# A change to a kernel

A Trainium2 kernel in raw Bass. Each change is traced through the code before it is run; then its result is given, and at the end why.

## The inputs

From the reference program:

~~~python
kernel_name = 'mk_macaron_d1_jaxref_r8_9aa959'
~~~

The reference program's inputs, by name, type and shape:

~~~text
L0_attn_x: float32 [8, 512, 128]
L0_attn_w_q: float32 [128, 128]
L0_attn_w_k: float32 [128, 32]
L0_attn_w_v: float32 [128, 32]
L0_attn_w_o: float32 [128, 128]
L0_ffn_ln1_w: float32 [128]
L0_ffn_ln1_b: float32 [128]
L0_ffn_w_qkv: float32 [128, 384]
L0_ffn_w_proj: float32 [128, 128]
L0_ffn_ln2_w: float32 [128]
L0_ffn_ln2_b: float32 [128]
L0_ffn_gate_w: float32 [128, 8]
L0_ffn_gate_b: float32 [8]
L0_ffn_w1: float32 [8, 128, 512]
L0_ffn_w2: float32 [8, 512, 128]
~~~

## The kernel

This version passes the check below. Parts that the changes do not touch are left out, as marked.

~~~python
from collections import namedtuple
from contextlib import ExitStack
import numpy as np
import concourse.bass as bass
from concourse import mybir
F32 = mybir.dt.float32
F32R = mybir.dt.float32r
U32 = mybir.dt.uint32
ALU = mybir.AluOpType
ACT = mybir.ActivationFunctionType
AX = mybir.AxisListType
P = 128
B, S, D = 8, 512, 128
H, HD = 16, 8
QT = S // P
NT = B * QT
G, J = 4, 4
NG = B * G
KV = 4
E, HID = 8, 512
HT = HID // P
V1 = HD + 1
NBLK = NT + E
EPS = 1e-5
SCALE = float(1.0 / np.sqrt(HD))
MROW = 32
PAIRS = J // 2
KSLOT = PAIRS * S
TILE = 64
ROWS = 4 * HD
VCOLS = G * QT * J * V1
STORES = 16 * 2
def wait(eng, sem, value):
    if isinstance(value, int) and value <= 0:
        return
    eng.wait_ge(sem, value)
def batches(eng, body):
    for b in range(B):
        body(b)
def cols(tile, start, n):
    return tile[:, bass.ds(start, n)]
class Core:
    pass
def sems(ctx, nc, tag, names):
    handles, fields, values = [], [], []
    for entry in names.split():
        name, _, n = entry.partition(":")
        new = [nc.alloc_semaphore(name=f"{tag}_{name}{i}") for i in range(int(n or 1))]
        handles += new
        fields.append(name)
        values.append(new if n else new[0])
    def clear():
        nc.clear_and_free_semaphores(handles)
        nc.all_engine_barrier()
    ctx.callback(clear)
    return namedtuple("Sems", fields)(*values)
def layer_norm(dve, c, s, value, src, dst, var_ready, std_ready, count):
    nc = c.nc
    dve.sem_inc(s.held, 1)
    for t in range(QT):
        ins = nc.vector.bn_stats(c.stats[:, t, :], src(t))
    ins.then_inc(s.ln, 1)
    dve.wait_ge(s.ln, value + 1)
    dve.sem_inc(s.held, 1)
    for t in range(QT):
        ins = nc.vector.bn_aggr(c.moments[:, t, :], c.stats[:, t, :])
    ins.then_inc(s.ln, 1)
    dve.wait_ge(s.ln, value + 2)
    nc.vector.tensor_scalar(c.vareps[:, :], c.moments[:, :, 1], EPS, None, ALU.add).then_inc(var_ready, 1)
    dve.wait_ge(std_ready, count + 1)
    nc.vector.reciprocal(c.rstd[:, :], c.std[:, :]).then_inc(s.ln, 1)
    dve.wait_ge(s.ln, value + 3)
    for t in range(QT):
        ins = nc.vector.tensor_scalar(dst(t), src(t), c.moments[:, t, 0:1], c.rstd[:, t:t + 1],
                                      ALU.subtract, ALU.mult)
    ins.then_inc(s.ln, 1)
    dve.wait_ge(s.ln, value + 4)
def square_root(act, c, var_ready, std_ready, count):
    act.wait_ge(var_ready, count + 1)
    c.nc.scalar.activation(c.std[:, :], c.vareps[:, :], ACT.Sqrt).then_inc(std_ready, 1)
def setup(nc, c, a):
    with ExitStack() as ctx:
        s = sems(ctx, nc, "set", "weights x zeroed swapped spread")
        block = ctx.enter_context(nc.Block())
        @block.sync
        def _(sp):
            loads = [
                (c.wqk[:, :], a["w_qk"]), (c.wv_ffn[:, :], a["w_v_ffn"]),
                (c.ln[:, 0:1], a["ln1_w"].rearrange("(p o) -> p o", o=1)),
                (c.ln[:, 1:2], a["ln1_b"].rearrange("(p o) -> p o", o=1)),
                (c.ln[:, 2:3], a["ln2_w"].rearrange("(p o) -> p o", o=1)),
                (c.ln[:, 3:4], a["ln2_b"].rearrange("(p o) -> p o", o=1)),
            ]
            late = [
                (c.wproj[:, :], a["w_proj"]),
                (c.wqk_mid[:, :], a["w_qk_mid"]), (c.wqk_rot[:, :], a["w_qk_rot"]),
                (c.wv[:, :], a["w_v"]), (c.wo[:, :], a["w_o"]),
                (c.gate_w[:, :], a["gate_w"]), (c.cos[:, :], a["cos"]), (c.sin[:, :], a["sin"]),
                (c.gate_b[:, :], a["gate_b"].rearrange("(o e) -> o e", o=1).broadcast_to((P, E))),
                (c.w1[:, :].rearrange("p (e n) -> p e n", e=E), a["w1"].rearrange("e p n -> p e n")),
                (c.w2[:, :].rearrange("p (g n) -> p g n", g=E * HT), a["w2"].rearrange("e (k p) n -> p (e k) n", p=P)),
            ]
            c.late_loads = len(late) + NBLK // 8
            for b in range(B):
                sp.dma_start(cols(c.X, b * S, S).rearrange("p (t d) -> p t d", t=QT),
                             a["x"][b].rearrange("(t p) d -> p t d", p=P)).then_inc(s.x, 16)
            for dst, src in loads:
                sp.dma_start(dst, src).then_inc(s.weights, 16)
            for dst, src in late:
                sp.dma_start(dst, src).then_inc(c.late, 16)
            sp.wait_ge(s.zeroed, 1)
            for k in range(NBLK // 8):
                sp.dma_start(c.sorted_x[k * 8 * P:(k + 1) * 8 * P, :].rearrange("(p r) d -> p (r d)", p=P),
                             c.N[:, 0:8 * D]).then_inc(c.late, 16)
            sp.wait_ge(s.x, 16 * B)
        @block.gpsimd
        def _(pool):
            nc.gpsimd.memset(c.ident[:, :], 0.0)
            nc.gpsimd.memset(c.upper[:, :], 1.0)
            nc.gpsimd.memset(c.ones[:, :], 1.0).then_inc(s.spread, 1)
            pool.wait_ge(s.spread, 1)
            nc.gpsimd.affine_select(out=c.ident[:, :], in_=c.ident[:, :], compare_op=ALU.not_equal, fill=1.0,
                                    base=0, pattern=[[-1, P]], channel_multiplier=1)
            nc.gpsimd.affine_select(out=c.upper[:, :], in_=c.upper[:, :], compare_op=ALU.is_gt, fill=0.0,
                                    base=0, pattern=[[1, P]], channel_multiplier=-1)
            nc.gpsimd.iota(c.blocks_i[:, :], pattern=[[1, NBLK]], base=0, channel_multiplier=0)
            nc.gpsimd.iota(c.thresh_i[:, :], pattern=[[P, NT]], base=0, channel_multiplier=0)
            nc.gpsimd.iota(c.down_i[:, :], pattern=[[-1, E]], base=E, channel_multiplier=0).then_inc(s.spread, 1)
        @block.vector
        def _(dve):
            nc.vector.memset(c.N[:, 0:8 * D], 0.0).then_inc(s.zeroed, 1)
            nc.vector.memset(c.reset[:, :], 1.0).then_inc(s.swapped, 1)
            nc.vector.memset(c.V[:, :], 1.0)
            nc.vector.memset(c.bank[7], 0.0)
            dve.wait_ge(s.swapped, 1)
            nc.vector.memset(c.reset[:, :].rearrange("p (e t) -> p e t", e=E)[:, :, 0:1], 0.0)
            dve.wait_ge(s.spread, 2)
            nc.vector.tensor_copy(c.blocks[:, :], c.blocks_i[:, :])
            nc.vector.tensor_copy(c.thresh[:, :], c.thresh_i[:, :])
            nc.vector.tensor_copy(c.down[:, :], c.down_i[:, :])
            dve.wait_ge(s.weights, 16 * 6)
def gather_outputs(pool, c, b, gathered):
    for t in range(QT * b, QT * (b + 1)):
        pool.indirect_dma_start(
            c.N[:, t * D:(t + 1) * D], None,
            c.sorted_y[:, :], bass.IndirectOffsetOnAxis(ap=c.pos[:, t:t + 1], axis=0)).then_inc(gathered, 16)
def combine(dve, c, s, b, gathered, count):
    dve.wait_ge(gathered, count)
    n, y, x = (cols(v, b * S, S) for v in (c.N, c.Y, c.X))
    c.nc.vector.tensor_tensor(n, n, y, ALU.add).then_inc(s.summed, 1)
    dve.wait_ge(s.summed, b + 1)
    c.nc.vector.scalar_tensor_tensor(out=x, in0=n, scalar=0.5, in1=x, op0=ALU.mult, op1=ALU.add)\
        .then_inc(s.combined, 1)
def project(nc, c, stage, ffn, gather):
    norms = 2 if ffn else 1
    with ExitStack() as ctx:
        s = sems(ctx, nc, f"p{stage}", "ln held var std transposed zT qk_ready v_ready "
                 "hi lo v_staged stored:2 rot gathered summed combined rings")
        block = ctx.enter_context(nc.Block())
        w = c.work
        n_sb, zT = w[:, 0:512], w[:, 512:1024]
        hi = [w[:, 1024:1536], w[:, 1536:2048]]
        lo = [w[:, 2048:2560], w[:, 2560:3072]]
        rot = [w[:, 3072:3584], w[:, 3584:4096]]
        rot2 = [w[:, 4096:4608], w[:, 4608:5120]]
        T, qkp, vp, swp = c.bank[0], [c.bank[1], c.bank[2]], c.bank[3], [c.bank[4], c.bank[5]]
        if ffn:
            wts = [c.wqk[:, 0:D], c.wqk[:, D:2 * D]]
            wv, nv = c.wv_ffn[:, :], D
# ... lines 170 to 172 left out
        wsw = [c.wqk_rot[:, 0:D], c.wqk_rot[:, D:2 * D]]
        @block.gpsimd
        def _(pool):
            if gather:
                for b in range(B):
                    gather_outputs(pool, c, b, s.gathered)
                    pool.wait_ge(s.gathered, 16 * QT * (b + 1))
            if stage == 0:
                nc.gpsimd.memset(c.Q[:, :].bitcast(F32), 0.0)
                nc.gpsimd.memset(c.K0[:, :].bitcast(F32), 0.0)
                nc.gpsimd.memset(c.K[:, :].bitcast(F32), 0.0).then_inc(s.rings, 1)
                pool.wait_ge(s.rings, 1)
                for tile in range(2):
                    r = TILE * tile + ROWS
                    nc.gpsimd.memset(c.K[r:r + 2, :].bitcast(F32), -1.0)
        @block.vector
        def _(dve):
            def norm(b):
                if gather:
                    combine(dve, c, s, b, s.gathered, 16 * QT * (b + 1))
                    dve.wait_ge(s.combined, b + 1)
                if ffn:
                    layer_norm(dve, c, s, b * 8, lambda t: cols(c.X, b * S + t * D, D),
                               lambda t: cols(c.Y, b * S + t * D, D), s.var, s.std, 2 * b)
                    wait(dve, s.transposed, b)
                    layer_norm(dve, c, s, b * 8 + 4, lambda t: cols(c.Y, b * S + t * D, D),
                               lambda t: n_sb[:, t * D:(t + 1) * D], s.var, s.std, 2 * b + 1)
                else:
                    wait(dve, s.transposed, b)
                    layer_norm(dve, c, s, b * 4, lambda t: cols(c.X, b * S + t * D, D),
                               lambda t: n_sb[:, t * D:(t + 1) * D], s.var, s.std, b)
            def low_parts(b):
                if not ffn:
                    for i in range(2):
                        dve.wait_ge(s.qk_ready, 2 * b + i + 1)
                        wait(dve, s.lo, 2 * b)
                        nc.vector.tensor_tensor(rot[i], qkp[i], c.cos[:, :], ALU.mult)
                        nc.vector.tensor_tensor(rot2[i], swp[i], c.sin[:, :], ALU.mult).then_inc(s.rot, 1)
                    for i in range(2):
                        dve.wait_ge(s.rot, 4 * b + i + 1)
                        nc.vector.tensor_tensor(rot[i], rot[i], rot2[i], ALU.add).then_inc(s.rot, 1)
                for i in range(2):
                    dve.wait_ge(s.hi, 2 * b + i + 1)
                    wait(dve, s.stored[i], STORES * b)
                    full = qkp[i] if ffn else rot[i]
                    nc.vector.tensor_tensor(lo[i].bitcast(F32R), full, hi[i], ALU.subtract).then_inc(s.lo, 1)
            norm(0)
            for b in range(B):
                if b + 1 < B:
                    norm(b + 1)
                low_parts(b)
        @block.scalar
        def _(act):
            def roots(b):
                for k in range(norms):
                    square_root(act, c, s.var, s.std, norms * b + k)
            def evacuate(b):
                act.wait_ge(s.transposed, b + 1)
                wait(act, s.v_ready, b)
                if ffn:
                    nc.scalar.activation(zT, T[:, :], ACT.Identity, bias=c.ln[:, 1:2],
                                         scale=c.ln[:, 0:1]).then_inc(s.zT, 1)
                else:
                    nc.scalar.activation(zT, T[:, :], ACT.Copy).then_inc(s.zT, 1)
                if b + 1 < B:
                    roots(b + 1)
                for i in range(2):
                    wait(act, s.stored[i], STORES * b)
                    if ffn:
                        act.wait_ge(s.qk_ready, 2 * b + i + 1)
                        full = qkp[i]
                    else:
                        act.wait_ge(s.rot, 4 * b + i + 3)
                        full = rot[i]
                    nc.scalar.activation(hi[i].bitcast(F32R), full, ACT.Copy).then_inc(s.hi, 1)
                act.wait_ge(s.v_ready, b + 1)
                vs = cols(c.V, b * VCOLS, VCOLS).rearrange("p (g k j e) -> p g k j e", g=G, k=QT, j=J)
                for t in range(QT):
                    src = vp[:, t * P:t * P + nv]
                    if ffn:
                        src = src.rearrange("p (g j d) -> p g j d", g=G, j=J)
                    else:
                        src = src.rearrange("p (g j d) -> p g j d", g=G, j=1).broadcast_to((P, G, J, HD))
                    nc.scalar.activation(vs[:, :, t, :, 0:HD], src, ACT.Copy).then_inc(s.v_staged, 1)
            roots(0)
            for b in range(B):
                evacuate(b)
        @block.tensor
        def _(pe):
            def body(b):
                pe.wait_ge(s.ln, b * 4 * norms + 4 * norms)
                wait(pe, s.zT, b)
                for t in range(QT):
                    ins = nc.tensor.transpose(T[:, t * P:(t + 1) * P], n_sb[:, t * D:(t + 1) * D], c.ident[:, :])
                ins.then_inc(s.transposed, 1)
                pe.wait_ge(s.zT, b + 1)
                wait(pe, s.lo, 2 * b)
                for i in range(2):
                    if not ffn:
                        nc.tensor.matmul(swp[i], wsw[i], zT, start=True, stop=True)
                    nc.tensor.matmul(qkp[i], wts[i], zT, start=True, stop=True).then_inc(s.qk_ready, 1)
                wait(pe, s.v_staged, b * QT)
                for t in range(QT):
                    ins = nc.tensor.matmul(vp[:, t * P:t * P + nv], zT[:, t * P:(t + 1) * P], wv, start=True, stop=True)
                ins.then_inc(s.v_ready, 1)
            batches(pe, body)
        @block.sync
        def _(sp):
            def store(scratch, b, part, src, done):
                sp.dma_start(scratch[b * G:(b + 1) * G, :, part, :, :].rearrange("g t d n -> (g t) (d n)"), src).then_inc(done, 16)
            def body(b):
                sp.wait_ge(s.hi, 2 * b + 1)
                store(c.q_scratch, b, 0, hi[0], s.stored[0])
                sp.wait_ge(s.hi, 2 * b + 2)
                store(c.k_scratch, b, 0, hi[1], s.stored[1])
                sp.wait_ge(s.lo, 2 * b + 1)
                store(c.q_scratch, b, 1, lo[0], s.stored[0])
                sp.wait_ge(s.lo, 2 * b + 2)
                store(c.k_scratch, b, 1, lo[1], s.stored[1])
            batches(sp, body)
            for i in range(2):
                sp.wait_ge(s.stored[i], STORES * B)
            if stage == 0:
                sp.wait_ge(c.late, 16 * c.late_loads)
RING = 4
EXPS = 3
AHEAD = 2
def ring_turns():
    turns = {}
    def turn(*name):
        turns[name] = len(turns)
    def maxima(n, qt):
        for j in range(J):
            turn("max", n, qt, j)
# ... lines 307 to 318 left out
    return turns
def attend(nc, c, stage, ffn):
    with ExitStack() as ctx:
        s = sems(ctx, nc, f"t{stage}", "filled freed first max_hi max_rows:4 q_loaded:4 k_loaded:4 "
# ... lines 323 to 333 left out
        def mcol(n, j, qt):
            return 16 * (n % 2) + 8 * (j % 2) + 4 * (j // 2) + qt
        @block.sync
        def _(sp):
            def load_q(n):
                wait(sp, s.scores, QT * J * (n - 3))
                g = n % G
                for tile in range(2):
                    for part in range(2):
                        r = TILE * tile + 2 * HD * part
                        src = c.q_scratch[n, tile, part, :, :].rearrange("(o d) n -> o d n", o=1).broadcast_to((2, HD, KSLOT))
                        sp.dma_start(c.Q[r:r + 2 * HD, g * KSLOT:(g + 1) * KSLOT].bitcast(F32),
                                     src).then_inc(s.q_loaded[g], 16)
            def rows_of_max(n):
                g = n % G
                if n:
                    sp.wait_ge(s.freed, turns["rows", n] + 1)
                else:
                    sp.wait_ge(s.first, 2)
                for i in range(2):
                    for tile in range(2):
                        r = TILE * tile + ROWS + i
                        sp.dma_start(c.Q[r:r + 1, g * KSLOT:(g + 1) * KSLOT].bitcast(F32).rearrange("o (a n) -> o a n", n=P),
                                     c.maxT[8 * tile:8 * tile + 8, (2 * (g % 2) + i) * P:(2 * (g % 2) + i + 1) * P].bitcast(F32))\
                            .then_inc(s.max_rows[g], 16)
            for n in range(3):
                load_q(n)
            rows_of_max(0)
            for n in range(NG):
                if n + 3 < NG:
                    load_q(n + 3)
                if n + 1 < NG:
                    rows_of_max(n + 1)
            for g in range(G):
                sp.wait_ge(s.max_rows[g], 64 * B)
        @block.gpsimd
        def _(pool):
            def load_k(n):
                wait(pool, s.scores, QT * J * (n - 3))
                g = n % G
                for tile in range(2):
                    src = c.k_scratch[n, tile, :, :, :].rearrange("(o h) d n -> o (h d) n", o=1).broadcast_to((2, 2 * HD, KSLOT))
                    for copy in (c.K0, c.K):
                        pool.dma_start(copy[TILE * tile:TILE * tile + ROWS, g * KSLOT:(g + 1) * KSLOT].bitcast(F32), src)\
                            .then_inc(s.k_loaded[g], 16)
            for n in range(NG):
                load_k(n)
# ... lines 381 to 451 left out
        @block.scalar
        def _(act):
            def copy_out(n):
                act.wait_ge(s.pv, 4 * n + 4)
                if n:
                    act.wait_ge(s.filled, turns["out", n - 1] + 1)
                nc.scalar.activation(c.outT[:, :], outp[:, :], ACT.Copy).then_inc(s.out_copied, 1)
            for n in range(NG):
                for kt in range(QT):
                    if kt == 1 and n:
                        copy_out(n - 1)
                    wait(act, s.pv, QT * n + kt - 3)
                    for j in range(J):
                        x = (n * QT + kt) * J + j
                        act.wait_ge(s.scores, x + 1)
                        nc.scalar.activation(prob[:, kt, j ^ 1, :], scp[x % EXPS][:, :], ACT.Exp,
                                             scale=SCALE).then_inc(s.probs, 1)
            copy_out(NG - 1)
        @block.vector
        def _(dve):
# ... lines 472 to 480 left out
            def split_max(n):
# ... lines 482 to 491 left out
                lo = c.maxT[:, (2 * (n % 2) + 1) * P:(2 * (n % 2) + 2) * P]
                nc.vector.tensor_copy(hi, bank[0:16, 0:P]).then_inc(s.max_hi, 1)
                dve.wait_ge(s.max_hi, n + 1)
                ins = nc.vector.tensor_tensor(lo, bank[0:16, 0:P], hi.bitcast(F32), ALU.subtract)
# ... lines 496 to 501 left out
            def normalise(n):
                u = turns["out", n]
                dve.wait_ge(s.filled, u + 1)
                turned = ring[u % RING].rearrange("p (t j r) -> p t j r", t=QT, j=J)
                rec = cols(c.recip, n % 2 * QT * J, QT * J).rearrange("p (t j) -> p t j", t=QT)
                nc.vector.reciprocal(rec, turned[:, :, :, HD]).then_inc(s.recip, 1)
                dve.wait_ge(s.recip, n + 1)
                dst = cols(c.N, n // G * S, S).rearrange("p (t g j d) -> p t g j d", t=QT, g=G, j=J)[:, :, n % G, :, :]
                nc.vector.tensor_tensor(dst, turned[:, :, :, 0:HD],
                                        rec.rearrange("p t (j o) -> p t j o", o=1).broadcast_to((P, QT, J, HD)),
                                        ALU.mult).then_inc(s.freed, 1)
            for n in range(AHEAD):
                for qt in range(QT):
# ... lines 515 to 525 left out
            normalise(NG - 1)
def finish_attention(nc, c, stage, ffn):
    with ExitStack() as ctx:
        s = sems(ctx, nc, f"o{stage}", "staged turned aT proj added ln held var std nT uT logit logged kept")
        block = ctx.enter_context(nc.Block())
        w = c.work
        a_sb, aT, n_sb, uT = w[:, 0:512], w[:, 512:1024], w[:, 1024:1536], w[:, 1536:2048]
        T, pp, T2, lp = c.bank[0], c.bank[1], c.bank[2], c.bank[3]
        weight = c.wproj if ffn else c.wo
        res = c.Y if ffn else c.X
        def ahead(eng, body):
            body(0, True)
            with eng.Fori(1, B - 1) as b:
                body(b, True)
            body(B - 1, False)
        @block.gpsimd
        def _(pool):
            def stage_in(b):
                wait(pool, s.turned, b)
                nc.gpsimd.tensor_copy(a_sb, cols(c.N, b * S, S)).then_inc(s.staged, 1)
            stage_in(0)
            stage_in(1)
            with pool.Fori(1, B - 1) as b:
                stage_in(b + 1)
        @block.tensor
        def _(pe):
            def project_out(b):
                pe.wait_ge(s.staged, b + 1)
                wait(pe, s.aT, b)
                for t in range(QT):
                    ins = nc.tensor.transpose(T[:, t * P:(t + 1) * P], a_sb[:, t * P:(t + 1) * P], c.ident[:, :])
                ins.then_inc(s.turned, 1)
                pe.wait_ge(s.aT, b + 1)
                wait(pe, s.added, b)
                for t in range(QT):
                    ins = nc.tensor.matmul(pp[:, t * P:(t + 1) * P], aT[:, t * P:(t + 1) * P], weight[:, :],
                                           start=True, stop=True)
                ins.then_inc(s.proj, 1)
            def gate(b):
                pe.wait_ge(s.ln, 4 * b + 4)
                wait(pe, s.uT, b)
                for t in range(QT):
                    ins = nc.tensor.transpose(T2[:, t * P:(t + 1) * P], n_sb[:, t * P:(t + 1) * P], c.ident[:, :])
                ins.then_inc(s.nT, 1)
                pe.wait_ge(s.uT, b + 1)
                wait(pe, s.logged, b)
                for t in range(QT):
                    ins = nc.tensor.matmul(lp[:, t * E:(t + 1) * E], uT[:, t * P:(t + 1) * P], c.gate_w[:, :],
                                           start=True, stop=True)
                ins.then_inc(s.logit, 1)
            def body(b, more):
                if more:
                    project_out(b + 1)
                if ffn:
                    gate(b)
            project_out(0)
            ahead(pe, body)
        @block.scalar
        def _(act):
            def copy_in(b):
                act.wait_ge(s.turned, b + 1)
                wait(act, s.proj, b)
                nc.scalar.activation(aT, T[:, :], ACT.Copy).then_inc(s.aT, 1)
            def body(b, more):
                if more:
                    copy_in(b + 1)
                if ffn:
                    square_root(act, c, s.var, s.std, b)
                    act.wait_ge(s.nT, b + 1)
                    wait(act, s.logit, b)
                    nc.scalar.activation(uT, T2[:, :], ACT.Identity, bias=c.ln[:, 3:4],
                                         scale=c.ln[:, 2:3]).then_inc(s.uT, 1)
                    nc.scalar.activation(cols(c.N, b * S, S), n_sb, ACT.Copy).then_inc(s.kept, 1)
            copy_in(0)
            ahead(act, body)
        @block.vector
        def _(dve):
            def add(b):
                dve.wait_ge(s.proj, b + 1)
                nc.vector.tensor_tensor(cols(res, b * S, S), pp[:, :], cols(res, b * S, S), ALU.add).then_inc(s.added, 1)
            def add_gate_bias(b):
                dve.wait_ge(s.logit, b + 1)
                nc.vector.tensor_tensor(
                    cols(c.logits, b * QT * E, QT * E).rearrange("p (t e) -> p t e", t=QT),
                    lp[:, 0:QT * E].rearrange("p (t e) -> p t e", t=QT),
                    c.gate_b[:, :].rearrange("p (o e) -> p o e", o=1).broadcast_to((P, QT, E)),
                    ALU.add).then_inc(s.logged, 1)
            def body(b, more):
                if ffn:
                    dve.wait_ge(s.added, b + 1)
                    wait(dve, s.nT, b)
                    wait(dve, s.kept, b)
                    layer_norm(dve, c, s, 4 * b, lambda t: cols(c.Y, b * S + t * D, D),
                               lambda t: n_sb[:, t * D:(t + 1) * D], s.var, s.std, b)
                if more:
                    add(b + 1)
                if ffn and not (isinstance(b, int) and b == 0):
                    add_gate_bias(b - 1)
            add(0)
            ahead(dve, body)
            if ffn:
                add_gate_bias(B - 1)
def route(nc, c, stage):
    with ExitStack() as ctx:
        s = sems(ctx, nc, f"r{stage}", "chain onehot counted positions scattered")
        block = ctx.enter_context(nc.Block())
        TE = NT * E
# ... lines 633 to 641 left out
        def te(x):
            return x.rearrange("p (t e) -> p t e", e=E)
        def et(x):
            return x.rearrange("p (e t) -> p e t", e=E)
        def inner(x, n):
            return x.rearrange("p (a o) -> p a o", o=1).broadcast_to((P, x.shape[1], n))
        def outer(x, n):
            return x.rearrange("p (o a) -> p o a", o=1).broadcast_to((P, n, x.shape[1]))
        @block.vector
        def _(dve):
            links = [0]
            def link(ins):
                links[0] += 1
                ins.then_inc(s.chain, 1)
                dve.wait_ge(s.chain, links[0])
            lg = te(c.logits[:, :])
            link(nc.vector.tensor_reduce(top, lg, AX.X, ALU.max))
# ... lines 659 to 685 left out
        def _(pe):
            pe.wait_ge(s.onehot, 1)
            nc.tensor.matmul(rank_ps[:, 0:TE], c.upper[:, :], onehot, start=True, stop=True).then_inc(s.counted, 1)
            nc.tensor.matmul(tot_ps[:, 0:TE], c.ones[:, :], onehot, start=True, stop=True).then_inc(s.counted, 1)
        @block.gpsimd
        def _(pool):
            pool.wait_ge(s.positions, 1)
            for t in range(NT):
                nc.gpsimd.indirect_dma_start(
                    c.sorted_x[:, :], bass.IndirectOffsetOnAxis(ap=c.pos[:, t:t + 1], axis=0),
                    c.N[:, t * D:(t + 1) * D], None).then_inc(s.scattered, 16)
            pool.wait_ge(s.scattered, 16 * NT)
def experts(nc, c, stage):
    with ExitStack() as ctx:
        s = sems(ctx, nc, f"e{stage}", "loaded:4 turned uT hidden gelu hidden_turned hT out out_copied stored:4")
# ... lines 701 to 705 left out
        uT = [w[:, 512:640], w[:, 640:768]]
# ... lines 707 to 709 left out
        Tp, hp, hTp, yp = [c.bank[0], c.bank[1]], [c.bank[2], c.bank[3]], [c.bank[4], c.bank[5]], [c.bank[6], c.bank[7]]
        def blocks(eng, step):
            for r in range(ring):
                step(r, r, 0)
# ... lines 714 to 719 left out
        def exists(i):
            return not isinstance(i, int) or i < NBLK
        @block.sync
        def _(sp):
            def load(i, r, k):
                wait(sp, s.turned, i - ring + 1)
                sp.dma_start(x_sb[r], c.sorted_x[bass.ds(i * P, P), :]).then_inc(s.loaded[r], 16)
            def step(i, r, k):
                if exists(i + 3):
                    load(i + 3, (r + 3) % ring, k)
            for i in range(3):
                load(i, i, 0)
            blocks(sp, step)
        @block.gpsimd
        def _(pool):
            def step(i, r, k):
                pool.wait_ge(s.out_copied, i + 1)
                pool.dma_start(c.sorted_y[bass.ds(i * P, P), :], y_sb[r]).then_inc(s.stored[r], 16)
            blocks(pool, step)
            for r in range(ring):
                pool.wait_ge(s.stored[r], 16 * NBLK // ring)
        @block.tensor
        def _(pe):
            def turn(i, r, k):
                pe.wait_ge(s.loaded[r], 16 * (k + 1))
                wait(pe, s.uT, i - 1)
                nc.tensor.transpose(Tp[r % 2][:, 0:P], x_sb[r], c.ident[:, :]).then_inc(s.turned, 1)
            def hidden(i, par, at):
                pe.wait_ge(s.uT, i + 1)
                wait(pe, s.gelu, i - 1)
                nc.tensor.matmul(hp[par][:, :], uT[par], cols(c.w1, at, HID), start=True, stop=True).then_inc(s.hidden, 1)
            def turn_hidden(i, par):
                pe.wait_ge(s.gelu, i + 1)
# ... lines 753 to 763 left out
            def expert(i):
                return pe.value_load(c.expert_at[0:1, bass.ds(i, 1)], min_val=0, max_val=(E - 1) * HID)
# ... lines 766 to 782 left out
        @block.scalar
        def _(act):
            def affine(i, par):
                act.wait_ge(s.turned, i + 1)
                wait(act, s.hidden, i - 1)
                nc.scalar.activation(uT[par], Tp[par][:, 0:P], ACT.Identity, bias=c.ln[:, 3:4],
                                     scale=c.ln[:, 2:3]).then_inc(s.uT, 1)
            def gelu(i, par):
                act.wait_ge(s.hidden, i + 1)
                wait(act, s.hidden_turned, i - 1)
                nc.scalar.activation(h_sb[par], hp[par][:, :], ACT.Gelu_apprx_tanh).then_inc(s.gelu, 1)
            def step(i, r, k):
                if exists(i + 2):
                    affine(i + 2, r % 2)
                if exists(i + 1):
                    gelu(i + 1, (r + 1) % 2)
            affine(0, 0)
            affine(1, 1)
            gelu(0, 0)
            blocks(act, step)
        @block.vector
        def _(dve):
            def step(i, r, k):
                dve.wait_ge(s.hidden_turned, i + 1)
                wait(dve, s.out, i - 1)
                nc.vector.tensor_copy(hT[r % 2], hTp[r % 2][:, :]).then_inc(s.hT, 1)
                dve.wait_ge(s.out, i + 1)
                wait(dve, s.stored[r], 16 * k)
                nc.vector.tensor_copy(y_sb[r], yp[r % 2][:, 0:D]).then_inc(s.out_copied, 1)
            blocks(dve, step)
def finish(nc, c, out):
    with ExitStack() as ctx:
        s = sems(ctx, nc, "fin", "gathered:8 summed combined stored")
        block = ctx.enter_context(nc.Block())
        @block.gpsimd
        def _(pool):
            for b in range(B):
                gather_outputs(pool, c, b, s.gathered[b])
        @block.vector
        def _(dve):
            for b in range(B):
                combine(dve, c, s, b, s.gathered[b], 16 * QT)
        @block.sync
        def _(sp):
            for b in range(B):
                sp.wait_ge(s.combined, b + 1)
                sp.dma_start(out[b].rearrange("(t p) d -> p t d", p=P),
                             cols(c.X, b * S, S).rearrange("p (t d) -> p t d", t=QT)).then_inc(s.stored, 16)
            sp.wait_ge(s.stored, 16 * B)
def build(nc, a, out):
    with ExitStack() as ctx:
        def sb(name, shape, dt=F32):
            return ctx.enter_context(nc.sbuf_tensor(name, shape, dt))
        c = Core()
        c.nc = nc
        c.late = ctx.enter_context(nc.semaphore("late"))
        c.X, c.Y, c.N = (sb(n, [P, B * S]) for n in ("X", "Y", "N"))
# ... lines 840 to 845 left out
        c.wqk_mid, c.wqk_rot, c.wv = sb("wqk_mid", [P, 2 * D]), sb("wqk_rot", [P, 2 * D]), sb("wv", [P, KV * HD])
        c.gate_w, c.gate_b, c.ln = sb("gate_w_sb", [P, E]), sb("gate_b_sb", [P, E]), sb("ln", [P, 4])
        c.cos, c.sin = sb("cos_sb", [P, S]), sb("sin_sb", [P, S])
        c.stats, c.moments = sb("stats", [P, QT, 6]), sb("moments", [P, QT, 2])
        c.vareps, c.std, c.rstd = sb("vareps", [P, QT]), sb("std", [P, QT]), sb("rstd", [P, QT])
        c.ident, c.upper, c.ones = sb("ident", [P, P]), sb("upper", [P, P]), sb("ones", [P, P])
        c.maxima = sb("maxima", [P, 32])
        c.maxT = sb("maxT", [16, 4 * P], F32R)
# ... lines 854 to 858 left out
        c.banks = banks = ctx.enter_context(nc.psum_tensor("banks", [P, 8 * 512], F32))
        c.bank = [banks[:, i * 512:(i + 1) * 512] for i in range(8)]
        c.q_scratch = nc.dram_tensor("q_scratch", [NG, 2, 2, HD, KSLOT], F32).ap()
        c.k_scratch = nc.dram_tensor("k_scratch", [NG, 2, 2, HD, KSLOT], F32).ap()
        c.sorted_x = nc.dram_tensor("sorted_x", [NBLK * P, D], F32).ap()
        c.sorted_y = nc.dram_tensor("sorted_y", [NBLK * P, D], F32).ap()
        setup(nc, c, a)
        for stage, ffn in enumerate((True, False, True)):
# ... lines 867 to 873 left out
def rope_tables():
    half = HD // 2
# ... lines 876 to 878 left out
    return (np.tile(np.concatenate([cos, cos]), (H, 1)), np.tile(np.concatenate([-sin, sin]), (H, 1)))
def by_tile(heads):
    return np.asarray(heads).reshape(G, PAIRS, 2, HD, -1).transpose(0, 2, 3, 1, 4).reshape(P, -1)
def kernel(**inputs):
# ... lines 883 to 894 left out
    def swapped(w):
        return w.reshape(D, H, 2, HD // 2)[:, :, ::-1, :].reshape(D, D)
    def columns(q, k):
        return np.ascontiguousarray(np.concatenate([by_tile(q.T).T, by_tile(k.T).T], axis=1))
# ... lines 899 to 906 left out
    for k, v in data.items():
        arrays[f"in_{k}"] = v
        args[k] = nc.dram_tensor(f"in_{k}", v.shape, mybir.dt.from_np(v.dtype), kind="ExternalInput").ap()
    out = nc.dram_tensor("out_x", (B, S, D), F32, kind="ExternalOutput").ap()
# ... lines 911 to 914 left out
~~~

## The check

Each version is built for the chip and then run in the instruction-level simulator with its race detector on. The run must end, and the outputs must be finite and agree with the reference within bounds. A version can fail by a data race, a semaphore race, a deadlock, NaN or inf, wrong values, a read of memory that it has not written, or a refusal by the build. The simulator fills memory that was never written with NaN and refuses most reads of bytes that still belong to an earlier tile.

## Change 1, to the kernel above

~~~diff
--- before.py
+++ after.py
@@ -54,30 +54,37 @@
         nc.all_engine_barrier()
     ctx.callback(clear)
     return namedtuple("Sems", fields)(*values)
-def layer_norm(dve, c, s, value, src, dst, var_ready, std_ready, count):
+def moments(dve, c, s, b, src):
     nc = c.nc
-    dve.sem_inc(s.held, 1)
+    stats, out = c.stats[:, b % 2, :, :], c.moments[:, b % 2, :, :]
     for t in range(QT):
-        ins = nc.vector.bn_stats(c.stats[:, t, :], src(t))
-    ins.then_inc(s.ln, 1)
-    dve.wait_ge(s.ln, value + 1)
-    dve.sem_inc(s.held, 1)
+        ins = nc.vector.bn_stats(stats[:, t, :], src[:, t * D:(t + 1) * D])
+    ins.then_inc(s.stats, 1)
+    dve.wait_ge(s.stats, b + 1)
+    wait(dve, s.normed, b - 1)
     for t in range(QT):
-        ins = nc.vector.bn_aggr(c.moments[:, t, :], c.stats[:, t, :])
-    ins.then_inc(s.ln, 1)
-    dve.wait_ge(s.ln, value + 2)
-    nc.vector.tensor_scalar(c.vareps[:, :], c.moments[:, :, 1], EPS, None, ALU.add).then_inc(var_ready, 1)
-    dve.wait_ge(std_ready, count + 1)
-    nc.vector.reciprocal(c.rstd[:, :], c.std[:, :]).then_inc(s.ln, 1)
-    dve.wait_ge(s.ln, value + 3)
-    for t in range(QT):
-        ins = nc.vector.tensor_scalar(dst(t), src(t), c.moments[:, t, 0:1], c.rstd[:, t:t + 1],
-                                      ALU.subtract, ALU.mult)
-    ins.then_inc(s.ln, 1)
-    dve.wait_ge(s.ln, value + 4)
-def square_root(act, c, var_ready, std_ready, count):
-    act.wait_ge(var_ready, count + 1)
-    c.nc.scalar.activation(c.std[:, :], c.vareps[:, :], ACT.Sqrt).then_inc(std_ready, 1)
+        ins = nc.vector.bn_aggr(out[:, t, :], stats[:, t, :])
+    ins.then_inc(s.moments, 1)
+def inverse_root(pool, link, c, value, out):
+    nc = c.nc
+    half, odd = c.root[:, 0:QT], c.root[:, QT:2 * QT]
+    link(nc.gpsimd.tensor_scalar(half, value, EPS, None, ALU.add))
+    link(nc.gpsimd.tensor_tensor(out, half, c.minus_half[:, :], ALU.pow))
+    link(nc.gpsimd.tensor_tensor(odd, out, out, ALU.mult))
+    link(nc.gpsimd.tensor_tensor(odd, odd, half, ALU.mult))
+    link(nc.gpsimd.tensor_scalar(odd, odd, -0.5, 1.5, ALU.mult, ALU.add))
+    link(nc.gpsimd.tensor_tensor(out, out, odd, ALU.mult))
+def chain(eng, sem):
+    count = [0]
+    def link(ins):
+        count[0] += 1
+        ins.then_inc(sem, 1)
+        eng.wait_ge(sem, count[0])
+    return link
+def by_token(x):
+    return x.rearrange("p (t d) -> p t d", t=QT)
+def each(x):
+    return x.rearrange("p (t o) -> p t o", o=1).broadcast_to((P, QT, D))
 def setup(nc, c, a):
     with ExitStack() as ctx:
         s = sems(ctx, nc, "set", "weights x zeroed swapped spread")
@@ -152,18 +159,17 @@
     c.nc.vector.scalar_tensor_tensor(out=x, in0=n, scalar=0.5, in1=x, op0=ALU.mult, op1=ALU.add)\
         .then_inc(s.combined, 1)
 def project(nc, c, stage, ffn, gather):
-    norms = 2 if ffn else 1
     with ExitStack() as ctx:
-        s = sems(ctx, nc, f"p{stage}", "ln held var std transposed zT qk_ready v_ready "
+        s = sems(ctx, nc, f"p{stage}", "stats moments normed steps transposed zT qk_ready v_ready "
                  "hi lo v_staged stored:2 rot gathered summed combined rings")
         block = ctx.enter_context(nc.Block())
         w = c.work
-        n_sb, zT = w[:, 0:512], w[:, 512:1024]
+        n_sb, zT = [w[:, 0:512], w[:, 5120:5632]], w[:, 512:1024]
         hi = [w[:, 1024:1536], w[:, 1536:2048]]
         lo = [w[:, 2048:2560], w[:, 2560:3072]]
         rot = [w[:, 3072:3584], w[:, 3584:4096]]
         rot2 = [w[:, 4096:4608], w[:, 4608:5120]]
-        T, qkp, vp, swp = c.bank[0], [c.bank[1], c.bank[2]], c.bank[3], [c.bank[4], c.bank[5]]
+        T, qkp, vp, swp = [c.bank[0], c.bank[6]], [c.bank[1], c.bank[2]], [c.bank[3], c.bank[7]], [c.bank[4], c.bank[5]]
         if ffn:
             wts = [c.wqk[:, 0:D], c.wqk[:, D:2 * D]]
             wv, nv = c.wv_ffn[:, :], D
@@ -173,10 +179,33 @@
         wsw = [c.wqk_rot[:, 0:D], c.wqk_rot[:, D:2 * D]]
         @block.gpsimd
         def _(pool):
+            link = chain(pool, s.steps)
+            r, both = c.rstd[:, 0:QT], c.rstd[:, QT:2 * QT]
+            def norm(b):
+                pool.wait_ge(s.moments, b + 1)
+                mean, var = c.moments[:, b % 2, :, 0], c.moments[:, b % 2, :, 1]
+                x, y, n = by_token(cols(c.X, b * S, S)), by_token(cols(c.Y, b * S, S)), by_token(n_sb[b % 2])
+                inverse_root(pool, link, c, var, r)
+                wait(pool, s.transposed, b - 1)
+                link(nc.gpsimd.tensor_tensor(n, x, each(mean), ALU.subtract))
+                if ffn:
+                    link(nc.gpsimd.tensor_tensor(y, n, each(r), ALU.mult))
+                    link(nc.gpsimd.tensor_tensor(both, r, r, ALU.mult))
+                    link(nc.gpsimd.tensor_tensor(both, both, var, ALU.mult))
+                    inverse_root(pool, link, c, both, r)
+                    nc.gpsimd.tensor_tensor(n, y, each(r), ALU.mult).then_inc(s.normed, 1)
+                else:
+                    nc.gpsimd.tensor_tensor(n, n, each(r), ALU.mult).then_inc(s.normed, 1)
+                pool.wait_ge(s.normed, b + 1)
+            if stage == 0:
+                link(nc.gpsimd.memset(c.minus_half[:, :], -0.5))
             if gather:
-                for b in range(B):
-                    gather_outputs(pool, c, b, s.gathered)
-                    pool.wait_ge(s.gathered, 16 * QT * (b + 1))
+                gather_outputs(pool, c, 0, s.gathered)
+                gather_outputs(pool, c, 1, s.gathered)
+            for b in range(B):
+                if gather and b + 2 < B:
+                    gather_outputs(pool, c, b + 2, s.gathered)
+                norm(b)
             if stage == 0:
                 nc.gpsimd.memset(c.Q[:, :].bitcast(F32), 0.0)
                 nc.gpsimd.memset(c.K0[:, :].bitcast(F32), 0.0)
@@ -191,16 +220,7 @@
                 if gather:
                     combine(dve, c, s, b, s.gathered, 16 * QT * (b + 1))
                     dve.wait_ge(s.combined, b + 1)
-                if ffn:
-                    layer_norm(dve, c, s, b * 8, lambda t: cols(c.X, b * S + t * D, D),
-                               lambda t: cols(c.Y, b * S + t * D, D), s.var, s.std, 2 * b)
-                    wait(dve, s.transposed, b)
-                    layer_norm(dve, c, s, b * 8 + 4, lambda t: cols(c.Y, b * S + t * D, D),
-                               lambda t: n_sb[:, t * D:(t + 1) * D], s.var, s.std, 2 * b + 1)
-                else:
-                    wait(dve, s.transposed, b)
-                    layer_norm(dve, c, s, b * 4, lambda t: cols(c.X, b * S + t * D, D),
-                               lambda t: n_sb[:, t * D:(t + 1) * D], s.var, s.std, b)
+                moments(dve, c, s, b, cols(c.X, b * S, S))
             def low_parts(b):
                 if not ffn:
                     for i in range(2):
@@ -223,19 +243,14 @@
                 low_parts(b)
         @block.scalar
         def _(act):
-            def roots(b):
-                for k in range(norms):
-                    square_root(act, c, s.var, s.std, norms * b + k)
             def evacuate(b):
                 act.wait_ge(s.transposed, b + 1)
                 wait(act, s.v_ready, b)
                 if ffn:
-                    nc.scalar.activation(zT, T[:, :], ACT.Identity, bias=c.ln[:, 1:2],
+                    nc.scalar.activation(zT, T[b % 2][:, :], ACT.Identity, bias=c.ln[:, 1:2],
                                          scale=c.ln[:, 0:1]).then_inc(s.zT, 1)
                 else:
-                    nc.scalar.activation(zT, T[:, :], ACT.Copy).then_inc(s.zT, 1)
-                if b + 1 < B:
-                    roots(b + 1)
+                    nc.scalar.activation(zT, T[b % 2][:, :], ACT.Copy).then_inc(s.zT, 1)
                 for i in range(2):
                     wait(act, s.stored[i], STORES * b)
                     if ffn:
@@ -248,33 +263,36 @@
                 act.wait_ge(s.v_ready, b + 1)
                 vs = cols(c.V, b * VCOLS, VCOLS).rearrange("p (g k j e) -> p g k j e", g=G, k=QT, j=J)
                 for t in range(QT):
-                    src = vp[:, t * P:t * P + nv]
+                    src = vp[b % 2][:, t * P:t * P + nv]
                     if ffn:
                         src = src.rearrange("p (g j d) -> p g j d", g=G, j=J)
                     else:
                         src = src.rearrange("p (g j d) -> p g j d", g=G, j=1).broadcast_to((P, G, J, HD))
                     nc.scalar.activation(vs[:, :, t, :, 0:HD], src, ACT.Copy).then_inc(s.v_staged, 1)
-            roots(0)
             for b in range(B):
                 evacuate(b)
         @block.tensor
         def _(pe):
+            def turn(b):
+                pe.wait_ge(s.normed, b + 1)
+                wait(pe, s.zT, b - 1)
+                for t in range(QT):
+                    ins = nc.tensor.transpose(T[b % 2][:, t * P:(t + 1) * P], n_sb[b % 2][:, t * D:(t + 1) * D], c.ident[:, :])
+                ins.then_inc(s.transposed, 1)
             def body(b):
-                pe.wait_ge(s.ln, b * 4 * norms + 4 * norms)
-                wait(pe, s.zT, b)
-                for t in range(QT):
-                    ins = nc.tensor.transpose(T[:, t * P:(t + 1) * P], n_sb[:, t * D:(t + 1) * D], c.ident[:, :])
-                ins.then_inc(s.transposed, 1)
+                if b + 1 < B:
+                    turn(b + 1)
                 pe.wait_ge(s.zT, b + 1)
                 wait(pe, s.lo, 2 * b)
                 for i in range(2):
                     if not ffn:
                         nc.tensor.matmul(swp[i], wsw[i], zT, start=True, stop=True)
                     nc.tensor.matmul(qkp[i], wts[i], zT, start=True, stop=True).then_inc(s.qk_ready, 1)
-                wait(pe, s.v_staged, b * QT)
+                wait(pe, s.v_staged, (b - 1) * QT)
                 for t in range(QT):
-                    ins = nc.tensor.matmul(vp[:, t * P:t * P + nv], zT[:, t * P:(t + 1) * P], wv, start=True, stop=True)
+                    ins = nc.tensor.matmul(vp[b % 2][:, t * P:t * P + nv], zT[:, t * P:(t + 1) * P], wv, start=True, stop=True)
                 ins.then_inc(s.v_ready, 1)
+            turn(0)
             batches(pe, body)
         @block.sync
         def _(sp):
@@ -526,104 +544,108 @@
             normalise(NG - 1)
 def finish_attention(nc, c, stage, ffn):
     with ExitStack() as ctx:
-        s = sems(ctx, nc, f"o{stage}", "staged turned aT proj added ln held var std nT uT logit logged kept")
+        s = sems(ctx, nc, f"o{stage}", "turned aT proj added stats moments normed steps nT uT logit logged")
         block = ctx.enter_context(nc.Block())
         w = c.work
-        a_sb, aT, n_sb, uT = w[:, 0:512], w[:, 512:1024], w[:, 1024:1536], w[:, 1536:2048]
-        T, pp, T2, lp = c.bank[0], c.bank[1], c.bank[2], c.bank[3]
+        aT, uT = [w[:, 0:512], w[:, 512:1024]], [w[:, 1024:1536], w[:, 1536:2048]]
+        T, pp, T2, lp = c.bank[0:2], c.bank[2:4], c.bank[4:6], c.bank[6:8]
         weight = c.wproj if ffn else c.wo
         res = c.Y if ffn else c.X
-        def ahead(eng, body):
-            body(0, True)
-            with eng.Fori(1, B - 1) as b:
-                body(b, True)
-            body(B - 1, False)
         @block.gpsimd
         def _(pool):
-            def stage_in(b):
-                wait(pool, s.turned, b)
-                nc.gpsimd.tensor_copy(a_sb, cols(c.N, b * S, S)).then_inc(s.staged, 1)
-            stage_in(0)
-            stage_in(1)
-            with pool.Fori(1, B - 1) as b:
-                stage_in(b + 1)
+            link = chain(pool, s.steps)
+            r = c.rstd[:, 0:QT]
+            def norm(b):
+                pool.wait_ge(s.moments, b + 1)
+                mean, var = c.moments[:, b % 2, :, 0], c.moments[:, b % 2, :, 1]
+                y, n = by_token(cols(c.Y, b * S, S)), by_token(cols(c.N, b * S, S))
+                inverse_root(pool, link, c, var, r)
+                link(nc.gpsimd.tensor_tensor(n, y, each(mean), ALU.subtract))
+                nc.gpsimd.tensor_tensor(n, n, each(r), ALU.mult).then_inc(s.normed, 1)
+                pool.wait_ge(s.normed, b + 1)
+            if ffn:
+                for b in range(B):
+                    norm(b)
         @block.tensor
         def _(pe):
+            def turn(b):
+                wait(pe, s.aT, b - 1)
+                for t in range(QT):
+                    ins = nc.tensor.transpose(T[b % 2][:, t * P:(t + 1) * P], c.N[:, b * S + t * P:b * S + (t + 1) * P], c.ident[:, :])
+                ins.then_inc(s.turned, 1)
             def project_out(b):
-                pe.wait_ge(s.staged, b + 1)
-                wait(pe, s.aT, b)
+                pe.wait_ge(s.aT, b + 1)
+                wait(pe, s.added, b - 1)
                 for t in range(QT):
-                    ins = nc.tensor.transpose(T[:, t * P:(t + 1) * P], a_sb[:, t * P:(t + 1) * P], c.ident[:, :])
-                ins.then_inc(s.turned, 1)
-                pe.wait_ge(s.aT, b + 1)
-                wait(pe, s.added, b)
-                for t in range(QT):
-                    ins = nc.tensor.matmul(pp[:, t * P:(t + 1) * P], aT[:, t * P:(t + 1) * P], weight[:, :],
+                    ins = nc.tensor.matmul(pp[b % 2][:, t * P:(t + 1) * P], aT[b % 2][:, t * P:(t + 1) * P], weight[:, :],
                                            start=True, stop=True)
                 ins.then_inc(s.proj, 1)
+            def turn_normed(b):
+                pe.wait_ge(s.normed, b + 1)
+                wait(pe, s.uT, b - 1)
+                for t in range(QT):
+                    ins = nc.tensor.transpose(T2[b % 2][:, t * P:(t + 1) * P], c.N[:, b * S + t * P:b * S + (t + 1) * P], c.ident[:, :])
+                ins.then_inc(s.nT, 1)
             def gate(b):
-                pe.wait_ge(s.ln, 4 * b + 4)
-                wait(pe, s.uT, b)
+                pe.wait_ge(s.uT, b + 1)
+                wait(pe, s.logged, b - 1)
                 for t in range(QT):
-                    ins = nc.tensor.transpose(T2[:, t * P:(t + 1) * P], n_sb[:, t * P:(t + 1) * P], c.ident[:, :])
-                ins.then_inc(s.nT, 1)
-                pe.wait_ge(s.uT, b + 1)
-                wait(pe, s.logged, b)
-                for t in range(QT):
-                    ins = nc.tensor.matmul(lp[:, t * E:(t + 1) * E], uT[:, t * P:(t + 1) * P], c.gate_w[:, :],
+                    ins = nc.tensor.matmul(lp[b % 2][:, t * E:(t + 1) * E], uT[b % 2][:, t * P:(t + 1) * P], c.gate_w[:, :],
                                            start=True, stop=True)
                 ins.then_inc(s.logit, 1)
-            def body(b, more):
-                if more:
-                    project_out(b + 1)
-                if ffn:
-                    gate(b)
-            project_out(0)
-            ahead(pe, body)
+            turn(0)
+            for b in range(B):
+                if b + 1 < B:
+                    turn(b + 1)
+                project_out(b)
+                if ffn and b:
+                    turn_normed(b - 1)
+                if ffn and b > 1:
+                    gate(b - 2)
+            if ffn:
+                turn_normed(B - 1)
+                gate(B - 2)
+                gate(B - 1)
         @block.scalar
         def _(act):
             def copy_in(b):
                 act.wait_ge(s.turned, b + 1)
-                wait(act, s.proj, b)
-                nc.scalar.activation(aT, T[:, :], ACT.Copy).then_inc(s.aT, 1)
-            def body(b, more):
-                if more:
+                wait(act, s.proj, b - 1)
+                nc.scalar.activation(aT[b % 2], T[b % 2][:, :], ACT.Copy).then_inc(s.aT, 1)
+            def affine(b):
+                act.wait_ge(s.nT, b + 1)
+                wait(act, s.logit, b - 1)
+                nc.scalar.activation(uT[b % 2], T2[b % 2][:, :], ACT.Identity, bias=c.ln[:, 3:4],
+                                     scale=c.ln[:, 2:3]).then_inc(s.uT, 1)
+            copy_in(0)
+            for b in range(B):
+                if b + 1 < B:
                     copy_in(b + 1)
-                if ffn:
-                    square_root(act, c, s.var, s.std, b)
-                    act.wait_ge(s.nT, b + 1)
-                    wait(act, s.logit, b)
-                    nc.scalar.activation(uT, T2[:, :], ACT.Identity, bias=c.ln[:, 3:4],
-                                         scale=c.ln[:, 2:3]).then_inc(s.uT, 1)
-                    nc.scalar.activation(cols(c.N, b * S, S), n_sb, ACT.Copy).then_inc(s.kept, 1)
-            copy_in(0)
-            ahead(act, body)
+                if ffn and b:
+                    affine(b - 1)
+            if ffn:
+                affine(B - 1)
         @block.vector
         def _(dve):
             def add(b):
                 dve.wait_ge(s.proj, b + 1)
-                nc.vector.tensor_tensor(cols(res, b * S, S), pp[:, :], cols(res, b * S, S), ALU.add).then_inc(s.added, 1)
+                nc.vector.tensor_tensor(cols(res, b * S, S), pp[b % 2][:, :], cols(res, b * S, S), ALU.add).then_inc(s.added, 1)
+                dve.wait_ge(s.added, b + 1)
             def add_gate_bias(b):
                 dve.wait_ge(s.logit, b + 1)
                 nc.vector.tensor_tensor(
                     cols(c.logits, b * QT * E, QT * E).rearrange("p (t e) -> p t e", t=QT),
-                    lp[:, 0:QT * E].rearrange("p (t e) -> p t e", t=QT),
+                    lp[b % 2][:, 0:QT * E].rearrange("p (t e) -> p t e", t=QT),
                     c.gate_b[:, :].rearrange("p (o e) -> p o e", o=1).broadcast_to((P, QT, E)),
                     ALU.add).then_inc(s.logged, 1)
-            def body(b, more):
+            for b in range(B):
+                add(b)
                 if ffn:
-                    dve.wait_ge(s.added, b + 1)
-                    wait(dve, s.nT, b)
-                    wait(dve, s.kept, b)
-                    layer_norm(dve, c, s, 4 * b, lambda t: cols(c.Y, b * S + t * D, D),
-                               lambda t: n_sb[:, t * D:(t + 1) * D], s.var, s.std, b)
-                if more:
-                    add(b + 1)
-                if ffn and not (isinstance(b, int) and b == 0):
-                    add_gate_bias(b - 1)
-            add(0)
-            ahead(dve, body)
+                    moments(dve, c, s, b, cols(c.Y, b * S, S))
+                    if b > 1:
+                        add_gate_bias(b - 2)
             if ffn:
+                add_gate_bias(B - 2)
                 add_gate_bias(B - 1)
 def route(nc, c, stage):
     with ExitStack() as ctx:
@@ -846,8 +868,8 @@
         c.wqk_mid, c.wqk_rot, c.wv = sb("wqk_mid", [P, 2 * D]), sb("wqk_rot", [P, 2 * D]), sb("wv", [P, KV * HD])
         c.gate_w, c.gate_b, c.ln = sb("gate_w_sb", [P, E]), sb("gate_b_sb", [P, E]), sb("ln", [P, 4])
         c.cos, c.sin = sb("cos_sb", [P, S]), sb("sin_sb", [P, S])
-        c.stats, c.moments = sb("stats", [P, QT, 6]), sb("moments", [P, QT, 2])
-        c.vareps, c.std, c.rstd = sb("vareps", [P, QT]), sb("std", [P, QT]), sb("rstd", [P, QT])
+        c.stats, c.moments = sb("stats", [P, 2, QT, 6]), sb("moments", [P, 2, QT, 2])
+        c.rstd, c.root, c.minus_half = sb("rstd", [P, 2 * QT]), sb("root", [P, 2 * QT]), sb("minus_half", [P, QT])
         c.ident, c.upper, c.ones = sb("ident", [P, P]), sb("upper", [P, P]), sb("ones", [P, P])
         c.maxima = sb("maxima", [P, 32])
         c.maxT = sb("maxT", [16, 4 * P], F32R)
~~~

### Trace

1. The diff, hunk by hunk.
- `layer_norm` and `square_root` go. New helpers are `moments` (DVE; `c.stats`, `c.moments` halves by `b % 2`; sems `stats`, `moments`, `normed`), `inverse_root` (Pool; `c.root`, `c.minus_half`, pow), `chain`, `by_token` and `each`.
- `project` head: sems `ln held var std` become `stats moments normed steps`. `n_sb` is doubled (work 0:512 and 5120:5632), T is banks 0/6, vp is banks 3/7.
- `project` Pool: `norm(b)` added; gathers 0 and 1 are issued up front, gather b+2 before `norm(b)`; the Pool wait on `s.gathered` is removed.
- `project` DVE: only `combine` and `moments` remain in `norm`.
- `project` ACT: roots removed, T and vp indexed by `b % 2`.
- `project` PE: `turn(b+1)` runs ahead of the matmuls; the vp wait becomes `(b - 1) * QT`.
- `finish_attention`: staging copy removed, `c.N` transposed directly, all banks doubled (T 0-1, pp 2-3, T2 4-5, lp 6-7), Pool normalises into `c.N`, Fori becomes a Python loop.
- `build`: `stats` and `moments` doubled, `vareps` and `std` dropped, `rstd` is 2*QT wide, `root` and `minus_half` new.

2. `moments`. `bn_stats` writes `stats[b%2]`, then `wait_ge(s.stats, b + 1)`, then `wait(dve, s.normed, b - 1)`, then `bn_aggr` writes `moments[b%2]`. At b=2 it overwrites slot 0, read by Pool `norm(0)`; the wait is normed >= 1, which `norm(0)` gives with its last op. Could `bn_stats(2)` overtake `bn_aggr(0)` reading `stats[0]`? `bn_stats(1)`, queued after `bn_aggr(0)`, was waited on through `s.stats` >= 2, and the Trainium skill gives the VectorE queue as strict FIFO. Closed.

3. `inverse_root`. Each op is linked, so the Pool waits for its own result each time, which meets the skill's warning that consecutive Pool instructions are no barrier between the cores. All operands are SBUF, so the PSUM ban on GpSimd is not touched. `c.minus_half` is written by `link(nc.gpsimd.memset(...))` in stage 0 before the first `norm`, and persists. Arithmetic: out = (v+eps)^-0.5, then out*(1.5 - 0.5*out²*(v+eps)), a Newton step with the right sign. The second norm uses var*r², the variance of y, whose mean is zero. Values agree.

4. Project Pool `norm`. `wait(pool, s.transposed, b - 1)` at b=2 requires transposed >= 1, so `turn(0)` has read `n_sb[0]`. `x` is complete because `s.moments` follows `bn_stats`, which followed `combine`'s waited `s.combined`. The next batch reuses `r` and `both` only after `wait_ge(s.normed, b + 1)`. In ffn, `y` overwrites `c.Y[b]`; `combine(b)`, which reads `c.Y[b]`, finished before `moments(b)`. Closed. The extent of `c.work` is in left-out lines, so 5120:5632 is not judged.

5. Project PE and ACT. `turn(b)` waits zT >= b-1: at b=2 zT >= 1 means `evacuate(0)` has read T[0]. zT itself is rewritten after `wait(act, s.v_ready, b)`. vp[b%2] at b=2 waits v_staged >= 4, batch 0's four copies; at b=7 it waits 24, batch 5's copies included. The banks used are 0 to 7, each in one role: 0,6 T; 1,2 qkp; 3,7 vp; 4,5 swp. Bank 7 was zeroed in setup; does anything need that zero afterwards? `experts` already writes bank 7 through `yp`, so the zero does not survive the first stage even in the passing code.

6. Deadlock in project. DVE: norm(0), norm(1), low_parts(0), norm(2) needing normed >= 1. Pool: norm(0) needs moments 1, norm(2) needs transposed >= 1. PE: turn(0), turn(1), then body(0) needing zT 1. ACT: evacuate(0) needs transposed 1. For b=7 no `turn(8)` is issued. None of these waits rests on work that waits for it; no cycle.

7. The gather path. Before: `gather_outputs(pool, c, b, s.gathered)` was followed by `pool.wait_ge(s.gathered, 16 * QT * (b + 1))`, so batch b+1 started only after batch b had landed. Now gathers 0 and 1 are issued back to back, and gather 2 before `norm(0)`, all with `.then_inc(gathered, 16)` on the one scalar `s.gathered`. DVE's `combine(0)` waits `dve.wait_ge(gathered, count)` with count 16*4*1 = 64.

8. Can 64 be reached before batch 0 has landed? Up to twelve indirect DMAs may be in flight before `norm(0)` starts, and their total is 192. The Trainium skill's DMA page says that each of up to 16 engines posts its own +1 when its part lands, that nothing orders DMAs across the engines, and that with two DMAs in flight on one semaphore a wait can pass early because the later DMA's completions fill the count. So 60 increments from batch 0 and 4 from batch 1 meet 64 while four shares of batch 0's rows are missing.

9. Does another line close that? `combine(0)`'s next act is `tensor_tensor(n, n, y, ALU.add)`, reading `c.N[0:512]` with only that wait before it. `norm(0)` on Pool comes after `s.moments`, hence after the combine. The Pool no longer waits on `s.gathered` anywhere. For the middle trip b=3 the wait is 256, while gathers 4 and possibly 5 are in flight: gather 5 is issued before `norm(3)`, which waits for moments 4, but Pool can issue it beforehand since `norm(2)` needs only moments 3. At the last trip, b=7, count 512 is the total of all gathers, so that one wait alone is sound. The kernel's own `finish` uses `gathered:8`, one semaphore per batch with count 16*QT, when gathers overlap. Here there is one. The suspicion stands: the wait can be met by different increments, and the `c.N` read is unordered against the gather's write as a consequence.

10. Is `gather` ever true? The call is in left-out lines, but `project` takes the argument, and expert outputs from stage 0 can reach X only through `combine` in a later `project`; `finish` is written for the end. It must be true after stage 0.

11. `finish_attention`. Pool writes `c.N[b]` after moments b+1, which follows `add(b)`, proj, aT and turned, so the transpose of `c.N[b]` is complete. T[b%2] waits aT b-1, pp waits added b-1, T2 waits uT b-1, lp waits logged b-1, aT waits proj b-1, uT waits logit b-1: each at b=2 requires batch 0's reader. Walk: PE turn(0), turn(1), project_out(0), turn(2), project_out(1), turn_normed(0), turn(3), project_out(2), turn_normed(1), gate(0); ACT copy_in 0,1,2, affine 0, copy_in 3, affine 1. DVE `add_gate_bias(0)` at b=2 follows `moments(2)`, which needs normed 1. No cycle; the tail runs gate 6 and 7 with add_gate_bias 6 and 7. `bn_stats` reads Y after `wait_ge(s.added, b + 1)`. When ffn is false, neither Pool nor DVE waits on unused semaphores.

12. Weighing. Stage 0 and `finish_attention` hold together. The only fault found is in the first `project` with gathering: overlapping DMAs share `s.gathered` while `combine` waits for partial totals. It is present on every trip but the last, as an ordering property rather than a value that needs bad luck, and the check has a race detector. The forecast is a semaphore race, with the data race on `c.N` as its consequence.

Verdict before the run: it fails with a semaphore race (chance of passing: 7 in 100).

### Result

The version failed with a semaphore race.

~~~text
SemaphoreRace: DVE (I-9047) waits for semaphore $115 p1_gathered0 >= 64, which can be met by Pool (I-8808) (incremented it to 16), Pool (I-8811) (incremented it to 32), Pool (I-8814) (incremented it to 48), Pool (I-8817) (incremented it to 64) and also by Pool (I-8832) (incremented it to 144), Pool (I-8835) (incremented it to 160), Pool (I-8838) (incremented it to 176), Pool (I-8841) (incremented it to 192): on hardware the wait may pass after either.
~~~

## Trying a fix

Steps 7 to 9 found this fault: DVE's wait for 64 on `p1_gathered0` is batch 0's, I-8808 to I-8817 are its gathers, and I-8832 to I-8841, reaching 192, are batch 2's. Each batch needs its own semaphore, as `finish` has.

~~~diff
--- before.py
+++ after.py
@@ -162,5 +162,5 @@
     with ExitStack() as ctx:
         s = sems(ctx, nc, f"p{stage}", "stats moments normed steps transposed zT qk_ready v_ready "
-                 "hi lo v_staged stored:2 rot gathered summed combined rings")
+                 "hi lo v_staged stored:2 rot gathered:8 summed combined rings")
         block = ctx.enter_context(nc.Block())
         w = c.work
@@ -201,9 +201,9 @@
                 link(nc.gpsimd.memset(c.minus_half[:, :], -0.5))
             if gather:
-                gather_outputs(pool, c, 0, s.gathered)
-                gather_outputs(pool, c, 1, s.gathered)
+                gather_outputs(pool, c, 0, s.gathered[0])
+                gather_outputs(pool, c, 1, s.gathered[1])
             for b in range(B):
                 if gather and b + 2 < B:
-                    gather_outputs(pool, c, b + 2, s.gathered)
+                    gather_outputs(pool, c, b + 2, s.gathered[b + 2])
                 norm(b)
             if stage == 0:
@@ -219,5 +219,5 @@
             def norm(b):
                 if gather:
-                    combine(dve, c, s, b, s.gathered, 16 * QT * (b + 1))
+                    combine(dve, c, s, b, s.gathered[b], 16 * QT)
                     dve.wait_ge(s.combined, b + 1)
                 moments(dve, c, s, b, cols(c.X, b * S, S))
~~~

Each batch's four gathers bring its own semaphore to exactly 64, the total `combine` waits for, so no other batch can meet that wait and the early gathers stay. Seven more semaphores are taken in `project`, while `finish` already takes eight for the same purpose. Stage 1 without `ffn` and the gathering stage 2 may still hide a second fault, since the first run stopped in `p1`; their printed waits show none. Chance of passing: 88 in 100.

The patched version passed the check.

The pass confirms the cause and the count of 64 per batch; the patched version was not run on a chip. The patch cures the fault and keeps the overlap; it costs seven semaphores. "Each batch needs its own semaphore" is too strong: batch b+3 is issued after `norm(b)`, so after batch b's wait, and three semaphores in rotation with cumulative counts would do. No printed place needs the same mending. The try speaks of "the gathering stage 2", which no printed line supports: the calls that pass `gather` are left out, and stage 1, without `ffn`, writes no new logits to route by, so stage 2 most likely gathers nothing.

## Why change 1 failed

The deciding rule comes from the message and from the Trainium skill's DMA page: DMAs in flight that share a semaphore can fill each other's count. In the passing kernel, `pool.wait_ge(s.gathered, 16 * QT * (b + 1))` after each batch protected these lines.

A chip could give wrong values: the page reports stale data observed on trn2 in that situation, so `combine` could add rows of `c.N` that have not landed.

The trace in hindsight. Steps 7 to 9 decided it, and their counts hold. Step 9 says that `norm(2)` needs only moments 3, but it also waits for transposed >= 1, as steps 4 and 6 say; gather 5 can still be issued before `combine(3)` waits.

Step 5 closes loosely. That `experts` writes bank 7 does not show that the first `attend`, likely run earlier, can do without the zero; now `vp[1]` overwrites it in stage 0. Some of the `attend` lines are left out. The patched version keeps that bank use and passes in the simulator.

Step 10 inferred that `gather` is true from left-out lines; `p1_gathered0` in the message settles it for stage 1. The room for work 5120:5632, left unjudged in step 4, is settled for the build by the pass.

To carry over. When a change lets batches of DMAs overlap by removing the wait between them, check whether a shared semaphore's partial totals are still waited on; unless later batches are issued only after that wait, or after the increments that it counts have arrived, as the removed wait on Pool ensured, of the counts on that semaphore only the total of everything issued on it proves that a given batch has landed.
